# A change to a kernel

A Trainium2 kernel in raw Bass. Each change is traced through the code before it is run; then its result is given, and at the end why.

## The inputs

From the reference program:

~~~python
kernel_name = 'mk_xattn_ffn_d1_seqx_r4_0881f4'
~~~

The reference program's inputs, by name, type and shape:

~~~text
x: float32 [4, 512, 512]
ctx_512: float32 [4, 512, 128]
L0_xattn_Wq: float32 [128, 128]
L0_xattn_Wk: float32 [128, 128]
L0_xattn_gamma_raw: float32 []
L0_ffn_router_weight: float32 [16, 512]
L0_ffn_router_bias: float32 [16]
L0_ffn_gate_up_proj: float32 [16, 512, 1024]
L0_ffn_gate_up_proj_bias: float32 [16, 1024]
L0_ffn_down_proj: float32 [16, 512, 512]
L0_ffn_down_proj_bias: float32 [16, 512]
~~~

## The kernel

This version passes the check below. Parts that the changes do not touch are left out, as marked.

~~~python
import concourse.bass as bass
from concourse import mybir
from contextlib import ExitStack
P = 128
NB, N, H = 4, 512, 512
C = 128
HEADS = 4
E, TOP_K, D = 16, 4, 512
RT = N // P
NT = NB * RT
TOKENS = NB * N
HC = H // P
KEEP = max(1, int(N * 0.3))
SIM_SCALE = 1.0 / ((C // HEADS) ** 0.5 * HEADS)
ALPHA, LIMIT = 1.702, 7.0
EPS = 1e-5
NEG = -3.0e38
GAINS = (0.8, 0.7, 0.6, 0.5, 0.4, 0.3)
QUANTILE, DENSITY = 0.54, 0.345
AIM = KEEP - 4.5
BIG = 2.0 ** 100
UNROLL = 4
TILES = -(-(TOKENS * TOP_K // P + E - 1) // UNROLL) * UNROLL
SLOTS = E * TOKENS
GU = 2 * D
WIDE = GU + H
TABLE = TILES + 4
LAPS = TILES // UNROLL
SURE = TOKENS * TOP_K // P // UNROLL - 1
FIELDS = {"expert": (0, 4, E - 1), "buffer": (0, 1, 1), "early_0": (4, 1, 1), "early_1": (5, 1, 1),
# ... lines 31 to 33 left out
HALF = HC // 2
RAW = (32 * HALF + 16, 32 * HALF)
def xattn_moe_kernel(nc, x, ctx_in, wq, wk, gamma_raw, rw, rb, gup, gupb, dwn, dwnb, out):
    f32r = mybir.dt.float32r
    fp32, u32, i32 = mybir.dt.float32, mybir.dt.uint32, mybir.dt.int32
    ALU = mybir.AluOpType
    ACT = mybir.ActivationFunctionType
    AX = mybir.AxisListType
    x_v = x.rearrange("b (r p) h -> p (b r) h", p=P)
    ctx_v = ctx_in.rearrange("b (r p) c -> p (b r) c", p=P)
    out_v = out.rearrange("b n h -> (b n) h")
    gup_v = gup.rearrange("e (c p) d -> e p c d", p=P)
    dwn_v = dwn.rearrange("e (c p) h -> e p c h", p=P)
    xn_d = nc.dram_tensor("xn_rows", [TOKENS + P, H], fp32, kind="Internal").ap()
    acc_d = nc.dram_tensor("acc_rows", [TOKENS + P, H], fp32, kind="Internal").ap()
    slot_d = nc.dram_tensor("slot_rows", [SLOTS + P, 2], u32, kind="Internal").ap()
    ctx = ExitStack()
    with ctx:
        def sb(name, shape, dt=fp32):
            return ctx.enter_context(nc.sbuf_tensor(name, shape, dt))
        def sem(name):
            return ctx.enter_context(nc.semaphore(name))
        banks = [ctx.enter_context(nc.psum_tensor(f"bank{i}", [P, 512], fp32)) for i in range(2)]
        bank67 = [ctx.enter_context(nc.psum_tensor(f"bank{i}", [P, 512], fp32)) for i in range(2, 4)]
        psG = [ctx.enter_context(nc.psum_tensor(f"gate_up_ps{i}", [P, GU], fp32)) for i in range(2)]
        ps_q, ps_k = banks
        ps_s = bank67
        ps_t = [psG[0][:, 0:512], psG[0][:, 512:1024]]
        ps_bd = [psG[1][:, 0:512], psG[0][:, 512:1024]]
        ps_m = psG[1][:, 512:1024]
        ps_logit = ps_m[:, 0:RT * E]
        ps_rank = ps_m[:, 64:64 + RT * E]
        ps_rw = ps_m[:, 128:128 + HC * E]
        ps_ok = ps_bd[0][:, 0:RT]
        ps_scT = ps_t[0][0:E, :]
        ps_x, ps_h = banks
        ps_y = bank67
        raw_w = sb("raw_w", [P, HC, WIDE])
        bgu = sb("bgu", [P, 3, GU])
        gslot = sb("gslot", [P, UNROLL, 2], u32)
        aslot = sb("aslot", [P, UNROLL, 2], u32)
        ident = sb("ident", [P, P])
        tile_tab = sb("tile_tab", [1, 2, TABLE], i32)
        laps_tab = sb("laps_tab", [1, 1], i32)
        slot_i = sb("slot_i", [P, NT * TOP_K], u32)
        payload = sb("payload", [P, NT * TOP_K, 2], u32)
        at = -(-nc.sbuf_base // 64) * 64
        half_bytes = 2 * HC * WIDE * 4
        w = nc.alloc_sbuf_tensor_at("w", [P, 2, 2, HC, WIDE], f32r, offset=at)
        even_half = sb("even_half", [P, half_bytes // 4 + 16])
        free = [at + 2 * half_bytes]
        def tile_sb(name, shape, dt=fp32):
            n = 4
            for d in shape[1:]:
                n *= d
            t = nc.alloc_sbuf_tensor_at(name, shape, dt, offset=free[0])
            free[0] += -(-n // 64) * 64
            return t
        xg = tile_sb("xg", [P, UNROLL, H])
        xh, xl = tile_sb("xh", [P, 2, H], f32r), tile_sb("xl", [P, 2, H], f32r)
        gu = tile_sb("gu", [P, GU])
        gc, uc = tile_sb("gc", [P, D]), tile_sb("uc", [P, D])
        sg, h1 = tile_sb("sg", [P, D]), tile_sb("h1", [P, D])
        hb = tile_sb("hb", [P, 2, D])
        hh, hl = tile_sb("hh", [P, 2, D], f32r), tile_sb("hl", [P, 2, D], f32r)
        yb = tile_sb("yb", [P, 2, H])
        x_sb = sb("x_sb", [P, NT, H])
        ctx_sb = sb("ctx_sb", [P, NT, C])
        wq_sb, wk_sb = sb("wq_sb", [P, C]), sb("wk_sb", [P, C])
        wqT, wkT = sb("wqT", [P, C]), sb("wkT", [P, C])
        rw_sb = sb("rw_sb", [E, H])
        rwT = sb("rwT", [P, HC * E])
        rb_sb = sb("rb_sb", [P, E])
        bd_sb = sb("bd_sb", [E, H])
        lower = sb("lower", [P, P])
        ones = sb("ones", [P, P])
        iota_e = sb("iota_e", [P, E])
        slot0_e = sb("slot0_e", [P, E])
        token_id = sb("token_id", [P, NT], i32)
        gam = sb("gam", [P, 4])
        eps_c = sb("eps_c", [P, 1])
        ctxT, qT, kT = sb("ctxT", [P, N]), sb("qT", [P, N]), sb("kT", [P, N])
        sim = sb("sim", [P, 2, RT, N])
        work = sb("work", [P, 2, N])
        junk = sb("junk", [P, RT, N], mybir.dt.bfloat16)
        minus_big = sb("minus_big", [P, 1])
        iota8 = sb("iota8", [P, 8])
        top8 = sb("top8", [P, RT, 8])
        pick = sb("pick", [P, RT, 8])
        above = sb("above", [P, RT])
        okv = sb("okv", [P, RT])
        okf = sb("okf", [P, 1])
        oki = sb("oki", [P, 1], i32)
        guess = sb("guess", [P, RT])
        nguess = sb("nguess", [P, 2, RT])
        slope = sb("slope", [P, 2, RT])
        signs = sb("signs", [P, 2, RT])
        step_u = sb("step_u", [P, 2, RT])
        st1 = sb("st1", [P, 2, RT, 6])
        mv1 = sb("mv1", [P, 2, RT, 2])
        sd1 = sb("sd1", [P, 2, RT])
        thr = sb("thr", [P, RT])
        A = sb("A", [P, RT, N])
        pads = (SLOTS + P) // P
        pad_i = A[:, 0, 0:pads].bitcast(i32)
        pad_rows = A[:].rearrange("p r n -> p (r n)")[:, N:N + 2 * pads].bitcast(i32).rearrange("p (a t) -> p a t", t=2)
        zero_rows = A[:, 3, :]
        x1 = sb("x1", [P, RT, N])
        xn2 = sb("xn2", [P, RT, N])
        xn2T = sb("xn2T", [P, RT, N])
        st = sb("st", [P, RT, 6])
        mv = sb("mv", [P, RT, 2])
        sd = sb("sd", [P, RT])
        rs = sb("rs", [P, RT])
        s1, b1 = sb("s1", [P, 2, RT]), sb("b1", [P, 2, RT])
        r2, b2 = sb("r2", [P, RT]), sb("b2", [P, RT])
        logit = sb("logit", [P, RT, E])
        best = sb("best", [P, RT, 8])
        best_i = sb("best_i", [P, RT, 8], u32)
        ek = sb("ek", [P, RT, TOP_K])
        dl = sb("dl", [P, RT, TOP_K])
        ex = sb("ex", [P, RT, TOP_K])
        ex_n = sb("ex_n", [P, RT, TOP_K])
        den = sb("den", [P, RT])
        score = sb("score", [P, RT, TOP_K])
        hot = sb("hot", [P, RT, TOP_K, E])
        hotv = sb("hotv", [P, RT, TOP_K, E])
        onehot = sb("onehot", [P, RT, E])
        before = sb("before", [P, NT + 1, E])
        dense = sb("dense", [P, RT, E])
        denseT = sb("denseT", [E, RT * P])
        pos = sb("pos", [P, RT, E])
        posk = sb("posk", [P, RT, TOP_K])
        base_out = xn2
        cnt = sb("cnt", [1, E])
        jtab = sb("jtab", [1, E])
        til = sb("til", [1, E])
        cum = sb("cum", [1, 2, E])
        ttab = sb("ttab", [1, TABLE])
        flat_a, flat_x = A[0:1].rearrange("p r n -> p (r n)"), xn2T[0:1].rearrange("p r n -> p (r n)")
        cmp_t = flat_a[:, 0:TABLE * E].rearrange("p (t e) -> p t e", e=E)
        tf = flat_a[:, TABLE * E:TABLE * (E + 8)].rearrange("p (w t) -> p w t", w=8)
        cmp_w = flat_x[:, 0:TABLE * E].rearrange("p (t e) -> p t e", e=E)
        word_f = flat_x[:, TABLE * (E + 1) + E * E:TABLE * (E + 3) + E * E].rearrange("p (w t) -> p w t", w=2)
        ncmp = flat_x[:, TABLE * E:TABLE * E + E * E].rearrange("p (t e) -> p t e", e=E)
        lapj = sb("lapj", [1, LAPS])
        S = {}
        for name in ("const_in", "ctx_in_s", "ctx_rest_in", "pad_out", "pool_c", "dve_c", "wT_ps", "wT_done", "gam_done",
                     "ctxT_ps", "ctxT_done", "q_ps", "k_ps", "qk_done", "s_ps", "s_done", "sig_done",
                     "a_done", "at_ps", "x1_done", "var1", "sd1", "aff1", "base_done", "var2", "sd2", "aff2",
                     "xn2_done", "xn2_out", "xt_ps", "xt_done", "logit_ps", "dl_done", "ex_done", "hot_done",
                     "rank_ps", "dense_done", "scT_ps", "scT_done", "bd_ps", "bo_done", "acc_out", "slots_done",
                     "payload_done", "scat", "chain", "cnt_ps", "table_done", "guess_done", "counted", "moved", "ok_done", "ok_ps",
                     "raw_in0", "raw_in1", "hi_done", "lo_done", "xT_ps", "xh_done", "xl_done", "gu_ps", "gu_read", "gc_done", "sg_done",
                     "h_done", "hT_ps", "hh_done", "hl_done", "y_ps", "y_done", "added",
                     "fin", "all_added", "achain", "pchain", "turn"):
            S[name] = sem(name)
        x_in = [sem(f"x_in{b}") for b in range(NB)]
        gslot_in = [sem(f"gslot_in{k}") for k in range(UNROLL)]
        aslot_in = [sem(f"aslot_in{k}") for k in range(UNROLL)]
        gathered = [sem(f"gathered{k}") for k in range(UNROLL)]
        def known(T, below=1):
            return isinstance(T, int) and T < below
        def word(eng, row, T):
            cell = tile_tab[0:1, row, T:T + 1] if isinstance(T, int) else tile_tab[0:1, row, bass.ds(T, 1)]
            return eng.value_load(cell, min_val=0, max_val=(1 << 24) - 1)
        def field(eng, value, name):
            at_bit, bits, most = FIELDS[name]
            return nc.s_assert_within(eng.snap((value >> at_bit) & ((1 << bits) - 1)), 0, most,
                                      skip_runtime_bounds_check_because="the table is built within these bounds")
        def final_lap(eng):
            return eng.value_load(laps_tab[0:1, 0:1], min_val=SURE, max_val=LAPS - 1)
        def slot_count(T, k):
            return 16 * ((T - k) // UNROLL + 1) if isinstance(T, int) else 4 * (T - k) + 16
        block = ctx.enter_context(nc.Block())
        @block.sync
        def _(sp):
            sp.dma_start(wq_sb[:], wq).then_inc(S["const_in"], 16)
            sp.dma_start(wk_sb[:], wk).then_inc(S["const_in"], 16)
            sp.dma_start(ctx_sb[:, 0:RT, :], ctx_v[:, 0:RT, :]).then_inc(S["ctx_in_s"], 16)
            sp.dma_start(rw_sb[:], rw).then_inc(S["const_in"], 16)
            sp.dma_start(bd_sb[:], dwnb).then_inc(S["const_in"], 16)
            sp.dma_start(rb_sb[:], rb.rearrange("(a e) -> a e", a=1).broadcast_to([P, E])).then_inc(S["const_in"], 16)
            sp.dma_start(gam[:, 0:1], gamma_raw.rearrange("(a e) -> a e", a=1).broadcast_to([P, 1])).then_inc(S["const_in"], 16)
            sp.dma_start(ctx_sb[:, RT:NT, :], ctx_v[:, RT:NT, :]).then_inc(S["ctx_rest_in"], 16)
            for b in range(NB):
                sp.dma_start(x_sb[:, b * RT:(b + 1) * RT, :], x_v[:, b * RT:(b + 1) * RT, :]).then_inc(x_in[b], 16)
            sp.wait_ge(S["dve_c"], 3)
            sp.dma_start(slot_d.rearrange("(p a) t -> p a t", p=P), pad_rows.bitcast(u32)).then_inc(S["pad_out"], 16)
            sp.dma_start(xn_d[TOKENS:TOKENS + P, :], zero_rows).then_inc(S["pad_out"], 16)
            sp.dma_start(acc_d[TOKENS:TOKENS + P, :], zero_rows).then_inc(S["pad_out"], 16)
            def load_half(e, h, bias_at, trio=0, j=0):
                gate_up, down, bias = (gup_v[e], dwn_v[e], gupb[e:e + 1, :]) if isinstance(e, int) else (
                    gup_v[bass.ds(e, 1)].rearrange("a p c d -> p (a c) d"),
                    dwn_v[bass.ds(e, 1)].rearrange("a p c d -> p (a c) d"), gupb[bass.ds(e, 1), :])
                done, at = S[f"raw_in{h}"], RAW[h] * (e if isinstance(e, int) else j)
                for c in range(HALF * h, HALF * (h + 1)):
                    if c % HALF:
                        if not isinstance(e, int):
                            sp.wait_ge(done, 3 * RAW[h] * trio + at)
                        elif e >= 2:
                            sp.wait_ge(done, at)
                    sp.dma_start(raw_w[:, c, 0:GU], gate_up[:, c, :]).then_inc(done, 16)
                    sp.dma_start(raw_w[:, c, GU:WIDE], down[:, c, :]).then_inc(done, 16)
                    at += 32
                    if c == 0:
                        sp.dma_start(bgu[:, bias_at, :], bias.broadcast_to([P, GU])).then_inc(done, 16)
                        at += 16
            load_half(0, 0, 0)
            load_half(0, 1, 0)
            for b in range(NB):
                rows = slice(b * N, (b + 1) * N)
                if b >= 2:
                    sp.wait_ge(S["lo_done"], HALF * (b - 1))
                    load_half(1, b - 2, 1)
                sp.wait_ge(S["xn2_done"], RT * (b + 1))
                sp.dma_start(xn_d[rows, :].rearrange("(r p) h -> p r h", p=P), xn2[:]).then_inc(S["xn2_out"], 16)
                sp.wait_ge(S["bo_done"], RT * (b + 1))
                sp.dma_start(acc_d[rows, :].rearrange("(r p) h -> p r h", p=P), base_out[:]).then_inc(S["acc_out"], 16)
            for e in range(2, min(4, E)):
                for h in range(2):
                    sp.wait_ge(S["lo_done"], HC * (e - 1) + HALF * (h + 1))
                    load_half(e, h, e % 3)
            with sp.Fori(1, (E - 1) // 3) as trio:
                for j in range(1, 4):
                    for h in range(2):
                        sp.wait_ge(S["lo_done"], HC * 3 * trio + (HC * (j - 1) + HALF * (h + 1)))
                        load_half(3 * trio + j, h, j % 3, trio, j)
            sp.wait_ge(S["all_added"], 1)
            sp.dma_start(out_v, acc_d[0:TOKENS, :]).then_inc(S["fin"], 16)
            sp.wait_ge(S["fin"], 16)
        @block.gpsimd
        def _(pool):
            c = S["pool_c"]
            pool.memset(ident[:], 0.0).then_inc(c, 1)
            pool.memset(lower[:], 1.0).then_inc(c, 1)
# ... lines 270 to 273 left out
            pool.affine_select(out=lower[:], in_=lower[:], compare_op=ALU.is_gt, fill=0.0, base=0,
                               pattern=[[1, P]], channel_multiplier=-1).then_inc(c, 1)
            kw = dict(allow_small_or_imprecise_dtypes=True)
            pool.iota(iota_e[:], pattern=[[1, E]], base=0, channel_multiplier=0, **kw).then_inc(c, 1)
            pool.iota(slot0_e[:], pattern=[[TOKENS, E]], base=0, channel_multiplier=0, **kw).then_inc(c, 1)
            pool.iota(token_id[:], pattern=[[P, NT]], base=0, channel_multiplier=1).then_inc(c, 1)
            pool.iota(pad_i, pattern=[[1, (SLOTS + P) // P]], base=0, channel_multiplier=1).then_inc(c, 1)
            pool.iota(jtab[:], pattern=[[P, E]], base=0, channel_multiplier=0, **kw).then_inc(c, 1)
# ... lines 282 to 285 left out
            def link(ins):
                n[0] += 1
                ins.then_inc(S["pchain"], 1)
                pool.wait_ge(S["pchain"], n[0])
            scattered = [0]
            def scatter(batches, count):
                for k in range(scattered[0], min(scattered[0] + count, batches * RT * TOP_K)):
                    if k == 0:
                        pool.wait_ge(S["pad_out"], 48)
                    if k % (RT * TOP_K) == 0:
                        pool.wait_ge(S["payload_done"], k // (RT * TOP_K) + 1)
                    pool.indirect_dma_start(slot_d, bass.IndirectOffsetOnAxis(slot_i[:, k:k + 1], 0),
                                            payload[:, k, :], None).then_inc(S["scat"], 16)
                    scattered[0] += 1
# ... lines 300 to 321 left out
            def gather(T, k):
                pool.wait_ge(gslot_in[k], slot_count(T, k))
                if not known(T, UNROLL):
                    pool.wait_ge(S["xT_ps"], T - UNROLL + 1)
                pool.sem_inc(S["turn"], 1)
                pool.indirect_dma_start(xg[:, k, :], None, xn_d,
                                        bass.IndirectOffsetOnAxis(gslot[:, k, 0:1], 0)).then_inc(gathered[k], 16)
            def add(T, k):
                pool.wait_ge(S["y_done"], T + 1)
                if not known(T):
                    pool.wait_ge(S["added"], 16 * T)
                pool.sem_inc(S["turn"], 1)
                pool.indirect_dma_start(acc_d, bass.IndirectOffsetOnAxis(aslot[:, k, 0:1], 0),
                                        yb[:, k % 2, :], None, compute_op=ALU.add).then_inc(S["added"], 16)
            def step(T, k):
                gather(T + 2, (k + 2) % UNROLL)
                if not known(T):
                    add(T - 1, (k - 1) % UNROLL)
# ... lines 340 to 357 left out
        def _(act):
            n = [0]
            def link(ins):
                n[0] += 1
                ins.then_inc(S["achain"], 1)
                act.wait_ge(S["achain"], n[0])
            act.wait_ge(S["const_in"], 96)
            nc.scalar.activation(gam[:, 1:2], gam[:, 0:1], ACT.Sigmoid).then_inc(S["gam_done"], 1)
            def ctx_copy(b):
                act.wait_ge(S["ctxT_ps"], b + 1)
                if b:
                    act.wait_ge(S["k_ps"], b)
                nc.scalar.copy(ctxT[:], ps_q[:]).then_inc(S["ctxT_done"], 1)
            def qk_copy(b):
                if b:
                    act.wait_ge(S["s_ps"], RT * b)
                act.wait_ge(S["q_ps"], b + 1)
                nc.scalar.copy(qT[:], ps_q[:]).then_inc(S["qk_done"], 1)
                act.wait_ge(S["k_ps"], b + 1)
                nc.scalar.copy(kT[:], ps_k[:]).then_inc(S["qk_done"], 1)
            def scores(b):
                for r in range(RT):
                    i = RT * b + r
                    act.wait_ge(S["s_ps"], i + 1)
                    if b >= 2:
                        act.wait_ge(S["a_done"], RT * (b - 1))
                    nc.scalar.copy(sim[:, b % 2, r, :], ps_s[i % 2][:]).then_inc(S["s_done"], 1)
            def deviations(b):
                act.wait_ge(S["var1"], b + 1)
                nc.scalar.activation(sd1[:], mv1[:, :, :, 1], ACT.Sqrt, bias=eps_c[:]).then_inc(S["sd1"], 1)
            def search(b):
                act.wait_ge(S["guess_done"], b + 1)
                if b:
                    act.wait_ge(S["counted"], RT * len(GAINS) * b)
                for it in range(len(GAINS)):
                    beside_search(b, it)
                    for r in range(RT):
                        if it and r % 2 == 0:
                            act.wait_ge(S["moved"], 2 * (len(GAINS) * b + it - 1) + r // 2 + 1)
                        nc.scalar.activation(junk[:, r, :], sim[:, b % 2, r, :], ACT.Sign, bias=nguess[:, b % 2, r:r + 1],
                                             accum_out=signs[:, b % 2, r:r + 1]).then_inc(S["counted"], 1)
            def gates(b):
                if b:
                    act.wait_ge(S["x1_done"], RT * b)
                    act.wait_ge(S["at_ps"], RT * b)
                else:
                    act.wait_ge(S["pad_out"], 48)
                for r in range(RT):
                    nc.scalar.activation(A[:, r, :], sim[:, b % 2, r, :], ACT.Sigmoid, scale=SIM_SCALE).then_inc(S["sig_done"], 1)
                act.wait_ge(S["aff1"], b + 1)
                for r in range(RT):
                    nc.scalar.activation(x_sb[:, RT * b + r, :], x_sb[:, RT * b + r, :], ACT.Identity,
                                         bias=b1[:, b % 2, r:r + 1], scale=s1[:, b % 2, r:r + 1]).then_inc(S["base_done"], 1)
            def norm(b):
# ... lines 412 to 422 left out
                for r in range(RT):
                    act.wait_ge(S["xt_ps"], RT * b + r + 1)
                    nc.scalar.copy(xn2T[:, r, :], ps_t[r % 2]).then_inc(S["xt_done"], 1)
            def exponentials(b):
                act.wait_ge(S["dl_done"], b + 1)
                nc.scalar.activation(ex[:], dl[:], ACT.Sigmoid).then_inc(S["ex_done"], 1)
                nc.scalar.activation(ex_n[:], dl[:], ACT.Sigmoid, scale=-1.0).then_inc(S["ex_done"], 1)
            def routed(b):
                act.wait_ge(S["scT_ps"], b + 1)
                if b:
                    act.wait_ge(S["bd_ps"], RT * b)
                nc.scalar.copy(denseT[:], ps_scT).then_inc(S["scT_done"], 1)
# ... lines 435 to 471 left out
            act.wait_ge(S["acc_out"], 16 * NB)
            act.wait_ge(S["xn2_out"], 16 * NB)
            act.wait_ge(S["bo_done"], NT)
            def load_slots(tile, k, buf, done):
                act.dma_start(buf[:, k, :], slot_d[bass.ds(tile * P, P), :]).then_inc(done[k], 16)
            def high_x(T, k):
                act.wait_ge(S["xT_ps"], T + 1)
                if not known(T, 2):
                    act.wait_ge(S["gu_ps"], T - 1)
                nc.scalar.copy(xh[:, k % 2, :], ps_x[:]).then_inc(S["xh_done"], 1)
            def high_h(T, k):
                act.wait_ge(S["hT_ps"], T + 1)
                if not known(T, 2):
                    act.wait_ge(S["y_ps"], T)
                nc.scalar.copy(hh[:, k % 2, :], ps_h[:]).then_inc(S["hh_done"], 1)
            def sigmoid(T, k):
                act.wait_ge(S["gc_done"], T + 1)
                if not known(T):
                    act.wait_ge(S["h_done"], T)
                nc.scalar.activation(sg[:], gc[:], ACT.Sigmoid, scale=ALPHA).then_inc(S["sg_done"], 1)
            def scale_y(T, k):
                act.wait_ge(aslot_in[k], slot_count(T, k))
                act.wait_ge(S["y_ps"], T + 2)
                if not known(T, 2):
                    act.wait_ge(S["added"], 16 * (T - 1))
                nc.scalar.mul(yb[:, k % 2, :], ps_y[k % 2][:],
                              aslot[:, k, 1:2].bitcast(fp32)).then_inc(S["y_done"], 1)
            def split_high(own, when):
                for h in range(2):
                    with act.If(field(act, own, f"{when}_{h}")):
                        buf = 1 - field(act, own, "buffer")
                        act.wait_ge(S[f"raw_in{h}"], RAW[h] * field(act, own, "expert") + 2 * RAW[h])
                        act.wait_ge(S["y_ps"], field(act, own, "start") + 1)
                        for c in range(HALF * h, HALF * (h + 1)):
                            nc.scalar.copy(w[:, bass.ds(buf, 1), 0, c, :].rearrange("p a d -> p (a d)"),
                                           raw_w[:, c, :]).then_inc(S["hi_done"], 1)
            def step(T, k):
                own, offs = word(act, 0, T), word(act, 1, T)
                load_slots(field(act, offs, "slots_3"), (k + 3) % UNROLL, gslot, gslot_in)
                if not known(T):
                    high_h(T - 1, (k - 1) % UNROLL)
                high_x(T + 1, (k + 1) % UNROLL)
                split_high(own, "early")
                sigmoid(T, k)
                if not known(T):
                    scale_y(T - 1, (k - 1) % UNROLL)
                split_high(own, "late")
                if not known(T, 3):
                    act.wait_ge(S["added"], 16 * (T - 2))
                load_slots(field(act, offs, "slots_1"), (k + 1) % UNROLL, aslot, aslot_in)
            load_slots(0, 0, gslot, gslot_in)
            load_slots(0, 0, aslot, aslot_in)
            act.wait_ge(S["table_done"], 1)
            final = final_lap(act)
            load_slots(field(act, word(act, 1, TABLE - 3 + 1), "slots_1"), 1, gslot, gslot_in)
            high_x(0, 0)
            load_slots(field(act, word(act, 1, TABLE - 3 + 2), "slots_1"), 2, gslot, gslot_in)
            for T in range(UNROLL * SURE):
                step(T, T % UNROLL)
            with act.Fori(SURE, final + 1) as lap:
                for k in range(UNROLL):
                    step(UNROLL * lap + k, k)
            high_h(UNROLL * final + (UNROLL - 1), UNROLL - 1)
            scale_y(UNROLL * final + (UNROLL - 1), UNROLL - 1)
        @block.tensor
        def _(pe):
            T_ = nc.tensor.transpose
            pe.wait_ge(S["pool_c"], 5)
            pe.wait_ge(S["const_in"], 96)
            T_(ps_k[:, 0:P], wq_sb[:], ident[:])
            T_(ps_k[:, P:2 * P], wk_sb[:], ident[:])
            for c in range(HC):
                last = T_(ps_rw[:, c * E:(c + 1) * E], rw_sb[:, c * P:(c + 1) * P], ident[0:E, 0:E])
            last.then_inc(S["wT_ps"], 1)
            pe.wait_ge(S["ctx_in_s"], 16)
            def project(b):
                if b:
                    pe.wait_ge(S["qk_done"], 2 * b)
                if b == 1:
                    pe.wait_ge(S["ctx_rest_in"], 16)
                for r in range(RT):
                    last = T_(ps_q[:, r * P:(r + 1) * P], ctx_sb[:, b * RT + r, :], ident[:])
                last.then_inc(S["ctxT_ps"], 1)
                pe.wait_ge(S["ctxT_done"], b + 1)
                if b == 0:
                    pe.wait_ge(S["wT_done"], 3)
                nc.tensor.matmul(ps_q[:], wqT[:], ctxT[:], start=True, stop=True).then_inc(S["q_ps"], 1)
                nc.tensor.matmul(ps_k[:], wkT[:], ctxT[:], start=True, stop=True).then_inc(S["k_ps"], 1)
            def scores(b):
                pe.wait_ge(S["qk_done"], 2 * b + 2)
                for r in range(RT):
                    i = RT * b + r
                    if i >= 2:
                        pe.wait_ge(S["s_done"], i - 1)
                    nc.tensor.matmul(ps_s[i % 2][:], qT[:, r * P:(r + 1) * P], kT[:], start=True, stop=True).then_inc(S["s_ps"], 1)
            def router_products(b, r):
                pe.wait_ge(S["xt_done"], RT * b + r + 1)
                for c in range(HC):
                    last = nc.tensor.matmul(ps_logit[:, r * E:(r + 1) * E], xn2T[:, r, c * P:(c + 1) * P],
                                            rwT[:, c * E:(c + 1) * E], start=(c == 0), stop=(c == HC - 1))
                return last
            def count_ok(b):
                pe.wait_ge(S["ok_done"], b + 1)
                if b >= 2:
                    pe.wait_ge(S["bo_done"], RT * (b - 1))
                nc.tensor.matmul(ps_ok, ones[:], okv[:], start=True, stop=True).then_inc(S["ok_ps"], 1)
            for b in range(2):
                project(b)
                scores(b)
            count_ok(0)
            for b in range(NB):
                if b + 2 < NB:
                    project(b + 2)
                pe.wait_ge(S["a_done"], RT * (b + 1))
                if b:
                    pe.wait_ge(S["scT_done"], b)
                if b:
                    pe.wait_ge(S["bo_done"], RT * b)
                for r in range(RT):
                    i = RT * b + r
                    if i >= 2:
                        pe.wait_ge(S["x1_done"], i - 1)
                    for j in range(RT):
                        last = T_(ps_t[r % 2][:, j * P:(j + 1) * P], A[:, j, r * P:(r + 1) * P], ident[:])
                    last.then_inc(S["at_ps"], 1)
                if b + 2 < NB:
                    scores(b + 2)
                pe.wait_ge(S["x1_done"], RT * (b + 1))
                if b:
                    pe.wait_ge(S["payload_done"], b)
                for r in range(RT):
                    i = RT * b + r
                    pe.wait_ge(S["xn2_done"], i + 1)
                    if i >= 2:
                        pe.wait_ge(S["xt_done"], i - 1)
                    for c in range(HC):
                        last = T_(ps_t[r % 2][:, c * P:(c + 1) * P], xn2[:, r, c * P:(c + 1) * P], ident[:])
                    last.then_inc(S["xt_ps"], 1)
                    if r:
                        router_products(b, r - 1)
                router_products(b, RT - 1).then_inc(S["logit_ps"], 1)
                if b + 1 < NB:
                    count_ok(b + 1)
                pe.wait_ge(S["hot_done"], b + 1)
                nc.tensor.matmul(ps_rank, lower[:], onehot[:].rearrange("p r e -> p (r e)"), start=True, stop=False)
                nc.tensor.matmul(ps_rank, ones[:], before[:, b * RT:(b + 1) * RT, :].rearrange("p r e -> p (r e)"),
                                 start=False, stop=True).then_inc(S["rank_ps"], 1)
                pe.wait_ge(S["dense_done"], b + 1)
                pe.wait_ge(S["payload_done"], b + 1)
                for r in range(RT):
                    last = T_(ps_scT[:, r * P:(r + 1) * P], dense[:, r, :], ident[:])
                last.then_inc(S["scT_ps"], 1)
                pe.wait_ge(S["scT_done"], b + 1)
                if b == NB - 1:
                    nc.tensor.matmul(ps_rank[:, 0:E], ones[:], before[:, NT, :], start=True, stop=True).then_inc(S["cnt_ps"], 1)
                for r in range(RT):
                    i = RT * b + r
                    if i >= 2:
                        pe.wait_ge(S["bo_done"], i - 1)
                    nc.tensor.matmul(ps_bd[r % 2], denseT[:, r * P:(r + 1) * P], bd_sb[:], start=True, stop=True).then_inc(S["bd_ps"], 1)
            pe.sem_inc(S["y_ps"], 1)
            pe.wait_ge(S["bo_done"], NT)
            def tr_x(T, k):
                pe.wait_ge(gathered[k], slot_count(T, k))
                if not known(T):
                    pe.wait_ge(S["xl_done"], T)
                for c in range(HC):
                    last = T_(ps_x[:, c * P:(c + 1) * P], xg[:, k, c * P:(c + 1) * P], ident[:])
                last.then_inc(S["xT_ps"], 1)
            def tr_h(T, k):
                pe.wait_ge(S["h_done"], T + 1)
                if not known(T):
                    pe.wait_ge(S["hl_done"], T)
                for c in range(HC):
                    last = T_(ps_h[:, c * P:(c + 1) * P], hb[:, k % 2, c * P:(c + 1) * P], ident[:])
                last.then_inc(S["hT_ps"], 1)
            def product(out_ps, high, low, buf, cols):
                n_mm = 3 * HC
                m = 0
                for c in range(HC):
                    rows = slice(c * P, (c + 1) * P)
                    for lhs, part in ((high, 0), (high, 1), (low, 0)):
                        last = nc.tensor.matmul(out_ps, lhs[:, rows],
                                                w[:, bass.ds(buf, 1), part, c, cols].rearrange("p a d -> p (a d)"),
                                                start=(m == 0), stop=(m == n_mm - 1))
                        m += 1
                return last
            def gate_up(T, k, half, buf):
                cols = slice(half * 512, (half + 1) * 512)
                last = product(psG[k % 2][:, cols], xh[:, k % 2, :], xl[:, k % 2, :], buf, cols)
                if half:
                    last.then_inc(S["gu_ps"], 1)
            def down(T, k, buf):
                pe.wait_ge(S["hl_done"], T + 1)
                if not known(T, 2):
                    pe.wait_ge(S["y_done"], T - 1)
                product(ps_y[k % 2][:], hh[:, k % 2, :], hl[:, k % 2, :], buf, slice(GU, WIDE)).then_inc(S["y_ps"], 1)
            def step(T, k):
                own = word(pe, 0, T)
                buf, need = field(pe, own, "buffer"), HC * field(pe, own, "expert") + HC
                pe.wait_ge(S["lo_done"], need)
                pe.wait_ge(S["xl_done"], T + 1)
                if not known(T, 2):
                    pe.wait_ge(S["gu_read"], T - 1)
                gate_up(T, k, 0, buf)
                if not known(T):
                    tr_h(T - 1, (k - 1) % UNROLL)
                tr_x(T + 1, (k + 1) % UNROLL)
                gate_up(T, k, 1, buf)
                if not known(T):
                    down(T - 1, (k - 1) % UNROLL, field(pe, own, "buffer_before"))
            tr_x(0, 0)
            pe.wait_ge(S["table_done"], 1)
            final = final_lap(pe)
            for T in range(UNROLL * SURE):
                step(T, T % UNROLL)
            with pe.Fori(SURE, final + 1) as lap:
                for k in range(UNROLL):
                    step(UNROLL * lap + k, k)
            last_tile = UNROLL * final + (UNROLL - 1)
            buf = field(pe, word(pe, 0, last_tile), "buffer")
            tr_h(last_tile, UNROLL - 1)
            down(last_tile, UNROLL - 1, buf)
        @block.vector
        def _(dve):
            n = [0]
            V = nc.vector
            def link(ins):
                n[0] += 1
                ins.then_inc(S["chain"], 1)
                dve.wait_ge(S["chain"], n[0])
            def send(ins):
                n[0] += 1
                ins.then_inc(S["chain"], 1)
            def join():
                dve.wait_ge(S["chain"], n[0])
            dve.wait_ge(S["pool_c"], 13)
            link(V.memset(pad_rows, 0))
            link(V.memset(minus_big[:], -BIG))
            V.memset(zero_rows, 0.0).then_inc(S["dve_c"], 1)
            V.memset(eps_c[:], EPS).then_inc(S["dve_c"], 1)
            V.tensor_scalar(pad_rows[:, :, 0], pad_i, P - 1, TOKENS, ALU.bitwise_and, ALU.bitwise_or).then_inc(S["dve_c"], 1)
            V.memset(before[:, 0, :], 0.0).then_inc(S["dve_c"], 1)
            V.tensor_copy(payload[:, :, 0].rearrange("p (i k) -> p i k", k=TOP_K),
                          token_id[:].bitcast(u32).unsqueeze(2).broadcast_to([P, NT, TOP_K])).then_inc(S["dve_c"], 1)
            dve.wait_ge(S["wT_ps"], 1)
            V.tensor_copy(wqT[:], ps_k[:, 0:P]).then_inc(S["wT_done"], 1)
            V.tensor_copy(wkT[:], ps_k[:, P:2 * P]).then_inc(S["wT_done"], 1)
            V.tensor_copy(rwT[:], ps_rw).then_inc(S["wT_done"], 1)
            dve.wait_ge(S["gam_done"], 1)
            link(V.tensor_scalar(gam[:, 2:3], gam[:, 1:2], 0.5, None, ALU.mult))
            link(V.tensor_scalar(gam[:, 3:4], gam[:, 1:2], -1.0, 1.0, ALU.mult, ALU.add))
            def x_statistics(b):
                dve.wait_ge(x_in[b], 16)
                for r in range(RT):
                    send(V.bn_stats(st1[:, 1, r, :], x_sb[:, b * RT + r, :]))
            def sim_statistics(b):
                for r in range(RT):
                    dve.wait_ge(S["s_done"], RT * b + r + 1)
                    send(V.bn_stats(st1[:, 0, r, :], sim[:, b % 2, r, :]))
                join()
                for w in range(2):
                    for r in range(RT):
                        ins = V.bn_aggr(mv1[:, w, r, :], st1[:, w, r, :])
                        if w == 0 or r < RT - 1:
                            send(ins)
                join()
                ins.then_inc(S["var1"], 1)
            def first_guess(b):
                dve.wait_ge(S["sd1"], b + 1)
                send(V.tensor_scalar(slope[:, b % 2, :], sd1[:, 0, :], 1.0 / (N * DENSITY), None, ALU.mult))
                V.scalar_tensor_tensor(out=nguess[:, b % 2, :], in0=sd1[:, 0, :], scalar=-QUANTILE, in1=mv1[:, 0, :, 0],
                                       op0=ALU.mult, op1=ALU.subtract).then_inc(S["guess_done"], 1)
                link(V.reciprocal(rs[:], sd1[:, 1, :]))
                link(V.tensor_scalar(rs[:], rs[:], gam[:, 3:4], None, ALU.mult))
                link(V.scalar_tensor_tensor(out=b1[:, b % 2, :], in0=mv1[:, 1, :, 0], scalar=-1.0, in1=rs[:],
                                            op0=ALU.mult, op1=ALU.mult))
                V.tensor_scalar(s1[:, b % 2, :], rs[:], 1.0, None, ALU.add).then_inc(S["aff1"], 1)
            def thresholds(b):
                dve.wait_ge(S["moved"], 2 * len(GAINS) * (b + 1))
                link(V.tensor_scalar(guess[:], nguess[:, b % 2, :], -1.0, None, ALU.mult))
                for pair in range(0, RT, 2):
                    for r in (pair, pair + 1):
                        send(V.scalar_tensor_tensor(out=work[:, r % 2, :], in0=sim[:, b % 2, r, :], scalar=guess[:, r:r + 1],
                                                    in1=minus_big[:].broadcast_to([P, N]), op0=ALU.is_ge, op1=ALU.mult,
                                                    accum_out=above[:, r:r + 1]))
                    join()
                    for r in (pair, pair + 1):
                        send(V.tensor_tensor(work[:, r % 2, :], work[:, r % 2, :], sim[:, b % 2, r, :], ALU.add))
                    join()
                    for r in (pair, pair + 1):
                        send(V.max(top8[:, r, :], work[:, r % 2, :]))
                    join()
                link(V.tensor_scalar(above[:], above[:], 1.0 / BIG, float(KEEP - 1), ALU.mult, ALU.add))
                link(V.tensor_tensor(pick[:], iota8[:].unsqueeze(1).broadcast_to([P, RT, 8]),
                                     above[:].unsqueeze(2).broadcast_to([P, RT, 8]), ALU.is_equal))
                V.tensor_reduce(okv[:], pick[:], AX.X, ALU.add).then_inc(S["ok_done"], 1)
                dve.wait_ge(S["ok_done"], b + 1)
                link(V.tensor_tensor(pick[:], pick[:], top8[:], ALU.mult))
                link(V.tensor_reduce(thr[:], pick[:], AX.X, ALU.add))
                dve.wait_ge(S["ok_ps"], b + 1)
                link(V.tensor_reduce(okf[:], ps_ok, AX.X, ALU.add))
                link(V.tensor_scalar(oki[:], okf[:], float(P * RT), None, ALU.is_lt))
                failed = dve.value_load(oki[0:1, 0:1], min_val=0, max_val=1)
                with dve.If(failed):
                    for r in range(RT):
                        V.tensor_copy(work[:, 0, :], sim[:, b % 2, r, :])
                        dve.drain()
                        with dve.Fori(0, (KEEP - 1) // 8):
                            V.max(top8[:, r, :], work[:, 0, :])
                            dve.drain()
                            V.match_replace(work[:, 0, :], top8[:, r, :], work[:, 0, :], NEG)
                            dve.drain()
                        V.max(top8[:, r, :], work[:, 0, :])
# ... lines 786 to 788 left out
            def add_bias(b, r):
                dve.wait_ge(S["xn2_out"], 16 * b + 16)
                dve.wait_ge(S["bd_ps"], RT * b + r + 1)
                V.tensor_tensor(base_out[:, r, :], ps_bd[r % 2], x1[:, r, :], ALU.add).then_inc(S["bo_done"], 1)
# ... lines 793 to 808 left out
            for b in range(NB):
# ... lines 810 to 826 left out
                for r in range(RT):
                    dve.wait_ge(S["at_ps"], RT * b + r + 1)
                    V.scalar_tensor_tensor(out=x1[:, r, :], in0=ps_t[r % 2], scalar=gam[:, 2:3],
                                           in1=x_sb[:, RT * b + r, :], op0=ALU.mult, op1=ALU.add).then_inc(S["x1_done"], 1)
                dve.wait_ge(S["x1_done"], RT * (b + 1))
# ... lines 832 to 851 left out
                link(V.tensor_tensor(logit[:], ps_logit.rearrange("p (r e) -> p r e", e=E),
                                     rb_sb[:].unsqueeze(1).broadcast_to([P, RT, E]), ALU.add))
                for r in range(RT):
                    send(V.max(best[:, r, :], logit[:, r, :]))
                join()
                for r in range(RT):
                    send(V.max_index(best_i[:, r, :], best[:, r, :], logit[:, r, :]))
                V.tensor_tensor(dl[:], best[:, :, 0:TOP_K], best[:, :, 0:1].broadcast_to([P, RT, TOP_K]),
                                ALU.subtract).then_inc(S["dl_done"], 1)
                join()
                link(V.tensor_copy(ek[:], best_i[:, :, 0:TOP_K]))
                link(V.tensor_tensor(hot[:].rearrange("p r k e -> p (r k) e"),
                                     iota_e[:].unsqueeze(1).broadcast_to([P, RT * TOP_K, E]),
                                     ek[:].rearrange("p r k -> p (r k)").unsqueeze(2).broadcast_to([P, RT * TOP_K, E]),
                                     ALU.is_equal))
                link(V.tensor_reduce(onehot[:], hot[:].rearrange("p r k e -> p r e k"), AX.X, ALU.add))
# ... lines 868 to 877 left out
                link(V.reciprocal(den[:], den[:]))
                link(V.tensor_tensor(score[:], ex[:], den[:].unsqueeze(2).broadcast_to([P, RT, TOP_K]), ALU.mult))
                link(V.tensor_tensor(hotv[:].rearrange("p r k e -> p (r k) e"), hot[:].rearrange("p r k e -> p (r k) e"),
                                     score[:].rearrange("p r k -> p (r k)").unsqueeze(2).broadcast_to([P, RT * TOP_K, E]),
                                     ALU.mult))
                V.tensor_reduce(dense[:], hotv[:].rearrange("p r k e -> p r e k"), AX.X, ALU.add).then_inc(S["dense_done"], 1)
                dve.wait_ge(S["dense_done"], b + 1)
                dve.wait_ge(S["rank_ps"], b + 1)
                link(V.tensor_tensor(pos[:], ps_rank.rearrange("p (r e) -> p r e", e=E),
                                     slot0_e[:].unsqueeze(1).broadcast_to([P, RT, E]), ALU.add))
                for r in range(RT):
                    send(V.tensor_tensor(hotv[:, r], hot[:, r], pos[:, r, :].unsqueeze(1).broadcast_to([P, TOP_K, E]), ALU.mult))
                join()
                link(V.tensor_reduce(posk[:], hotv[:], AX.X, ALU.add))
# ... lines 892 to 895 left out
            link(V.tensor_copy(cnt[:], ps_rank[0:1, 0:E]))
            link(V.tensor_tensor(ncmp, cnt[:].unsqueeze(2).broadcast_to([1, E, E]),
                                 jtab[:].unsqueeze(1).broadcast_to([1, E, E]), ALU.is_gt))
            link(V.tensor_reduce(til[:], ncmp, AX.X, ALU.add))
            link(V.tensor_scalar(til[:], til[:], 1.0, None, ALU.max))
# ... lines 901 to 910 left out
            link(V.tensor_scalar(laps_tab[:], tf[:, 0, 0:1], -1.0, None, ALU.add))
            link(V.tensor_tensor(cmp_t, ttab[:].unsqueeze(2).broadcast_to([1, TABLE, E]),
                                 cum[:, src, :].unsqueeze(1).broadcast_to([1, TABLE, E]), ALU.is_ge))
            link(V.tensor_reduce(tf[:, 0, :], cmp_t, AX.X, ALU.add))
            add_bias(NB - 1, 2)
            add_bias(NB - 1, 3)
            link(V.tensor_tensor(cmp_w, cmp_t, til[:].unsqueeze(1).broadcast_to([1, TABLE, E]), ALU.mult))
            link(V.tensor_reduce(tf[:, 1, :], cmp_w, AX.X, ALU.add))
            link(V.tensor_scalar(tf[:, 2, :], tf[:, 0, :], 3.0, None, ALU.is_ge))
# ... lines 920 to 931 left out
            def put(name, value, into):
                return V.scalar_tensor_tensor(out=into, in0=value, scalar=float(1 << FIELDS[name][0]), in1=into,
                                              op0=ALU.mult, op1=ALU.add)
# ... lines 935 to 968 left out
            def low_x(T, k):
                dve.wait_ge(S["xh_done"], T + 1)
                V.tensor_tensor(xl[:, k % 2, :], ps_x[:], xh[:, k % 2, :].bitcast(fp32),
                                ALU.subtract).then_inc(S["xl_done"], 1)
            def low_h(T, k):
                dve.wait_ge(S["hh_done"], T + 1)
                V.tensor_tensor(hl[:, k % 2, :], ps_h[:], hh[:, k % 2, :].bitcast(fp32),
                                ALU.subtract).then_inc(S["hl_done"], 1)
# ... lines 977 to 993 left out
            def split_low(own):
                for h in range(2):
                    early, late = FIELDS[f"early_{h}"][0], FIELDS[f"late_{h}"][0]
                    with dve.If(dve.snap(((own >> early) & 1) + ((own >> late) & 1))):
                        buf = dve.snap(1 - field(dve, own, "buffer"), min_val=0, max_val=1)
                        need = HC * field(dve, own, "expert") + HC
                        for c in range(HALF * h, HALF * (h + 1)):
                            dve.wait_ge(S["hi_done"], need + (c + 1))
                            V.tensor_tensor(w[:, bass.ds(buf, 1), 1, c, :].rearrange("p a d -> p (a d)"), raw_w[:, c, :],
                                            w[:, bass.ds(buf, 1), 0, c, :].rearrange("p a d -> p (a d)").bitcast(fp32),
                                            ALU.subtract).then_inc(S["lo_done"], 1)
            def step(T, k):
                own = word(dve, 0, T)
                if not known(T):
                    low_h(T - 1, (k - 1) % UNROLL)
                low_x(T + 1, (k + 1) % UNROLL)
                gate(T, k, field(dve, own, "bias"))
                split_low(own)
# ... lines 1012 to 1019 left out
_INS = ["x", "ctx_512", "L0_xattn_Wq", "L0_xattn_Wk", "L0_xattn_gamma_raw", "L0_ffn_router_weight",
        "L0_ffn_router_bias", "L0_ffn_gate_up_proj", "L0_ffn_gate_up_proj_bias", "L0_ffn_down_proj",
        "L0_ffn_down_proj_bias"]
_OUTS = [((4, 512, 512), "float32")]
def kernel(**inputs):
# ... lines 1025 to 1030 left out
    for name in _INS:
        a = _np.ascontiguousarray(_np.atleast_1d(_np.asarray(inputs[name])))
        arrays[f"in_{name}_dram"] = a
        args.append(nc.dram_tensor(f"in_{name}_dram", a.shape, _mybir.dt.from_np(a.dtype), kind="ExternalInput").ap())
    for i, (shape, dtype) in enumerate(_OUTS):
        dt = _mybir.dt.from_np(_np.dtype(dtype))
        args.append(nc.dram_tensor(f"out_{i}_dram", shape, dt, kind="ExternalOutput").ap())
# ... lines 1038 to 1041 left out
~~~

## The check

Each version is built for the chip and then run in the instruction-level simulator with its race detector on. The run must end, and the outputs must be finite and agree with the reference within bounds. A version can fail by a data race, a semaphore race, a deadlock, NaN or inf, wrong values, a read of memory that it has not written, or a refusal by the build. The simulator fills memory that was never written with NaN and refuses most reads of bytes that still belong to an earlier tile. The race detector takes semaphore waits and drains, with what follows from them, as order. Queue order serves between TensorE's matmuls and transposes, except in the row-tile case below; on another engine it does not order a compute instruction's write after an earlier compute instruction's read, whatever the distance. It also counts as data races, when nothing orders them, two engines on one PSUM bank and 32-partition quadrant, reads included; two matmuls from different row tiles of one tiling mode into one bank and quadrant; and two Pool instructions in which different Q7 cores both read or both write the same 16 partitions, the cores being counted from each operand's start partition. A wait on an engine's compute instruction covers its earlier compute instructions. Most reads of SBUF or PSUM bytes last written under another tensor's name are refused, padding included.

## Change 1, to the kernel above

~~~diff
--- before.py
+++ after.py
@@ -178,7 +178,7 @@
         ncmp = flat_x[:, TABLE * E:TABLE * E + E * E].rearrange("p (t e) -> p t e", e=E)
         lapj = sb("lapj", [1, LAPS])
         S = {}
-        for name in ("const_in", "ctx_in_s", "ctx_rest_in", "pad_out", "pool_c", "dve_c", "wT_ps", "wT_done", "gam_done",
+        for name in ("const_in", "ctx_in_s", "ctx_rest_in", "pad_out", "pool_c", "dve_c", "filler_done", "wT_ps", "wT_done", "gam_done",
                      "ctxT_ps", "ctxT_done", "q_ps", "k_ps", "qk_done", "s_ps", "s_done", "sig_done",
                      "a_done", "at_ps", "x1_done", "var1", "sd1", "aff1", "base_done", "var2", "sd2", "aff2",
                      "xn2_done", "xn2_out", "xt_ps", "xt_done", "logit_ps", "dl_done", "ex_done", "hot_done",
@@ -537,6 +537,7 @@
         def _(pe):
             T_ = nc.tensor.transpose
             pe.wait_ge(S["pool_c"], 5)
+            pe.wait_ge(S["filler_done"], 1)
             pe.wait_ge(S["const_in"], 96)
             T_(ps_k[:, 0:P], wq_sb[:], ident[:])
             T_(ps_k[:, P:2 * P], wk_sb[:], ident[:])
@@ -570,6 +571,9 @@
                     last = nc.tensor.matmul(ps_logit[:, r * E:(r + 1) * E], xn2T[:, r, c * P:(c + 1) * P],
                                             rwT[:, c * E:(c + 1) * E], start=(c == 0), stop=(c == HC - 1))
                 return last
+            def hold_clock(times):
+                for _ in range(times):
+                    nc.tensor.matmul(ps_t[1], w[:, 1, 0, 0, 0:P], w[:, 1, 0, 0, 0:512], start=True, stop=True)
             def count_ok(b):
                 pe.wait_ge(S["ok_done"], b + 1)
                 if b >= 2:
@@ -599,6 +603,7 @@
                 pe.wait_ge(S["x1_done"], RT * (b + 1))
                 if b:
                     pe.wait_ge(S["payload_done"], b)
+                hold_clock(10)
                 for r in range(RT):
                     i = RT * b + r
                     pe.wait_ge(S["xn2_done"], i + 1)
@@ -612,10 +617,12 @@
                 router_products(b, RT - 1).then_inc(S["logit_ps"], 1)
                 if b + 1 < NB:
                     count_ok(b + 1)
+                hold_clock(8)
                 pe.wait_ge(S["hot_done"], b + 1)
                 nc.tensor.matmul(ps_rank, lower[:], onehot[:].rearrange("p r e -> p (r e)"), start=True, stop=False)
                 nc.tensor.matmul(ps_rank, ones[:], before[:, b * RT:(b + 1) * RT, :].rearrange("p r e -> p (r e)"),
                                  start=False, stop=True).then_inc(S["rank_ps"], 1)
+                hold_clock(8)
                 pe.wait_ge(S["dense_done"], b + 1)
                 pe.wait_ge(S["payload_done"], b + 1)
                 for r in range(RT):
@@ -714,6 +721,7 @@
             V.memset(before[:, 0, :], 0.0).then_inc(S["dve_c"], 1)
             V.tensor_copy(payload[:, :, 0].rearrange("p (i k) -> p i k", k=TOP_K),
                           token_id[:].bitcast(u32).unsqueeze(2).broadcast_to([P, NT, TOP_K])).then_inc(S["dve_c"], 1)
+            V.tensor_copy(w[:, 1, 0, 0, 0:512], token_id[:, 0:1].broadcast_to([P, 512])).then_inc(S["filler_done"], 1)
             dve.wait_ge(S["wT_ps"], 1)
             V.tensor_copy(wqT[:], ps_k[:, 0:P]).then_inc(S["wT_done"], 1)
             V.tensor_copy(wkT[:], ps_k[:, P:2 * P]).then_inc(S["wT_done"], 1)
~~~

### Trace

1. The hunks, in order.
 - Name list: adds semaphore `filler_done`.
 - PE start: adds `pe.wait_ge(S["filler_done"], 1)`.
 - PE helper `hold_clock(times)`: matmuls into `ps_t[1]`, with `w[:, 1, 0, 0, 0:P]` stationary and `w[:, 1, 0, 0, 0:512]` moving.
 - PE batch loop: `hold_clock(10)` after the `x1_done` and `payload_done` waits, then `hold_clock(8)` before `hot_done` and `hold_clock(8)` after the rank products.
 - DVE start: a `tensor_copy` of `token_id[:, 0:1]`, broadcast to [128, 512], into `w[:, 1, 0, 0, 0:512]`, incrementing `filler_done`.

2. Semaphore: one increment, one wait for 1. Before the filler, DVE waits only on `pool_c` >= 13 and on its own `chain`; PE's first product comes later. Could this form a cycle? Pool's printed constant work waits for no PE work, so PE's wait is met. One more name leaves the count well under 256.

3. Source operand: `token_id` is written by the Pool `iota`, covered by `dve.wait_ge(S["pool_c"], 13)`. It is int32 [P, 1] with a broadcast, converted on output to f32r. Both are in SBUF, so DVE may do this. The matmul shapes are K=128, M=128, N=512, both operands f32r: one bank of fp32 output.

4. PSUM: `ps_t[1]` is `psG[0][:, 512:1024]`, also `ps_bd[1]`. Does a filler product meet a reader?
 - First call, b=0: PE has waited for `x1_done` >= 4, so DVE has finished reading the transposed gates. For b=1, `bo_done` >= 4 was also waited for earlier, covering `add_bias` of batch 0.
 - Second call: `router_products(b, 3)` waited for `xt_done` >= 4b+4, so ACT's last copy from `ps_t[1]` is complete. `count_ok` uses `psG[1]`, another bank.
 - Third call: nothing has read `ps_t[1]` since. The bias product for r=1 follows on the same queue with `start=True`. For b=3 the same waits hold. The bank is clean.

5. Where does `w[:, 1]` lie? `at` is `nc.sbuf_base` rounded up to 64; write B for the base and d = at − B, 0 <= d < 64. `w` is placed by hand at `at`. One buffer holds 2 × 4 × 1536 × 4 = 49152 bytes, so `w[:, 1, 0, 0, 0:512]` covers B+d+49152 to B+d+51200.

6. Which ordinary tensors lie beneath it? `even_half` is [P, 49152/4 + 16] fp32 = 49216 bytes, B to B+49216: it reserves buffer 0 only. The hand-placed tiles start at `at + 2 * half_bytes` and are allocated by offset. The next `sb` call is `x_sb` [P, 16, 512] fp32, 32768 bytes, from about B+49216. So the filler covers at most 64 bytes of `even_half`, then 1984+d bytes of `x_sb[:, 0, :]`, a row of 2048 bytes. The design lets buffer 1 share the space of the attention tensors, which are dead by the expert phase.

7. Is `x_sb[:, 0, :]` dead when the filler writes? No. SP issues `sp.dma_start(x_sb[:, b * RT:(b + 1) * RT, :], ...)` for b=0 with no wait on DVE, before its own `dve_c` wait. DVE's filler follows `pool_c` and its memsets with no `x_in[0]` wait; that wait comes later, in `x_statistics`. PE's `filler_done` wait orders nothing on SP. Two writes to the same bytes, DMA and DVE, have no order in either direction.

8. What follows on each schedule? If the DMA lands last, x survives, but the pair is still unordered. If the filler lands last, `bn_stats` reads x bytes last written under `w`'s name.

9. The filler products have a second fault. By `hold_clock(10)` with b=0, ACT has rewritten `x_sb[:, 0, :]` through the `ACT.Identity` activation, before `x1_done`. PE then reads these bytes as `w`, though their last writer used the name `x_sb`; that is a refused read. It comes much later than the load.

10. Later use of buffer 1 by `split_high` lies in the expert phase, after the `bo_done` wait, and PE order places all filler products before `y_ps`'s first increment, so those reads are ordered before it.

11. Weighing: the unordered DMA and DVE writes to `x_sb[:, 0, :]` exist on every schedule and come at the very start. The refused read under another name is second, and damaged x values third. The forecast is a data race between the x load and the filler copy.

Verdict before the run: it fails with a data race (chance of passing: 4 in 100).

### Result

The version failed with a data race.

~~~text
RaceCondition: Single-core race (core 0)
WRITE(x_sb) without proper synchronization with prior op WRITE(w_49) which is DVE instruction #8, but this WRITE is only synchronized with DVE instructions through #0. The current op is SDMA packets on HWDGE queue of SP (qSPDynamicHW) engines 0,1,2,3,4,5,6,7,8,9,10,11,12,13,14,15 (#8 on engine 0).
Prior Instruction I-31229 : DVE TensorCopy out=[dt.float32r@w_49_set+12288:[[24576, 128], [1, 512]]] in=[dt.int32@token_id_set:[[16, 128], [0, 512]]]  update:S[filler_done]++1
Current Instruction I-73 :  SP DMACopy out=[dt.float32@x_sb_set:[[8192, 128], [512, 4], [1, 512]]] in=[dt.float32@in_x_dram_set:[[512, 128], [65536, 4], [1, 512]]] queue=qSPDynamicHW mode=Copy oob_is_err=True cce_op=AluOpType.bypass single_packet=False ant_dge_precooked=True  update:S[x_in0]+=16
~~~

## Trying a fix

Step 7 found this: the prior write `w_49`+12288 elements, DVE #8, is the filler copy; the current one is SP's batch 0 load into `x_sb`. A wait would leave step 9's read and damaged x, so the filler needs bytes of its own.

~~~diff
--- before.py
+++ after.py
@@ -178,4 +178,5 @@
         ncmp = flat_x[:, TABLE * E:TABLE * E + E * E].rearrange("p (t e) -> p t e", e=E)
         lapj = sb("lapj", [1, LAPS])
+        filler = sb("filler", [P, 512], f32r)
         S = {}
         for name in ("const_in", "ctx_in_s", "ctx_rest_in", "pad_out", "pool_c", "dve_c", "filler_done", "wT_ps", "wT_done", "gam_done",
@@ -574,5 +575,5 @@
             def hold_clock(times):
                 for _ in range(times):
-                    nc.tensor.matmul(ps_t[1], w[:, 1, 0, 0, 0:P], w[:, 1, 0, 0, 0:512], start=True, stop=True)
+                    nc.tensor.matmul(ps_t[1], filler[:, 0:P], filler[:], start=True, stop=True)
             def count_ok(b):
                 pe.wait_ge(S["ok_done"], b + 1)
@@ -722,5 +723,5 @@
             V.tensor_copy(payload[:, :, 0].rearrange("p (i k) -> p i k", k=TOP_K),
                           token_id[:].bitcast(u32).unsqueeze(2).broadcast_to([P, NT, TOP_K])).then_inc(S["dve_c"], 1)
-            V.tensor_copy(w[:, 1, 0, 0, 0:512], token_id[:, 0:1].broadcast_to([P, 512])).then_inc(S["filler_done"], 1)
+            V.tensor_copy(filler[:], token_id[:, 0:1].broadcast_to([P, 512])).then_inc(S["filler_done"], 1)
             dve.wait_ge(S["wT_ps"], 1)
             V.tensor_copy(wqT[:], ps_k[:, 0:P]).then_inc(S["wT_done"], 1)
~~~

`filler` has one writer, and PE waits for it before every read. It follows `lapj`, beyond the hand-placed tiles, so nothing moves. The risk is space: the printed tensors sum to about 209,200 bytes per partition, and 2,048 more gives about 211,260 against 212,992, plus whatever the base holds. The products still write `ps_t[1]` where steps 4's waits keep the bank clear. A pass is likely. Chance of passing: 85 in 100.

The patched version passed the check.

The pass confirms that 2,048 more bytes per partition fit and that the check finds no fault left; the patched version was not run on a chip. The patch cures the fault, adds no order and gives up only that space. The first try's "A wait would leave step 9's read and damaged x" holds for a DVE wait on `x_in[0]`. Had SP waited on `filler_done`, x would have survived, leaving step 9's read.

## Why change 1 failed

The rule comes from the message: two writes to the same bytes, one by a DMA and one by a compute instruction, need synchronization. Before the change, the printed writes to buffer 1 of `w` came in the expert phase: ACT waits on `bo_done` at `NT` before it issues the high parts, and DVE waits on `hi_done` before the low parts. Splitting that already goes on during attention likely uses buffer 0, which `even_half` reserves.

A chip is exposed too: if the copy lands after the load, most of an x row in each partition holds token numbers. Not run.

The trace in hindsight. The forecast before the failing run was right. Step 7 decided it, on the overlap worked out in steps 5 and 6, which recounts correctly.

Step 10 ends right, but PE order alone, the reason it gives, is too little. The first increment of `y_ps` is a bare `pe.sem_inc`, and the Trainium skill's page "PSUM — Partial Sum Buffer" says that an increment on a sequencer instruction can fire while a matmul is still in flight. What orders the filler products before it is PE's last `scT_done` wait, fed by transposes issued after them. ACT's `bo_done` wait at `NT`, fed by the later bias products, covers them too.

Step 9's "before `x1_done`" rests on left-out DVE lines. Its refused read was never reached, and the patched version lacks it because PE reads `filler`.

To carry over. When a change uses a hand-placed tensor earlier than the kernel did, compute its byte range against the ordinary allocations beneath it and check that every read and write of those bytes is ordered with the new write.
